# A change to a kernel

A Trainium2 kernel in raw Bass. Each change is traced through the code before it is run; then its result is given, and at the end why.

## The inputs

From the reference program:

~~~python
kernel_name = 'mk_sandwich_d1_jaxref_r8_5b6e8d'
~~~

The reference program's inputs, by name, type and shape:

~~~text
L0_attn_x: float32 [1, 2048, 128]
L0_attn_W_DQ: float32 [128, 32]
L0_attn_W_UQ: float32 [32, 128]
L0_attn_W_QR: float32 [32, 64]
L0_attn_W_DKV: float32 [128, 32]
L0_attn_W_UK: float32 [32, 128]
L0_attn_W_UV: float32 [32, 128]
L0_attn_W_KR: float32 [128, 4]
L0_attn_W_O: float32 [128, 128]
L0_ffn_w1_w: float32 [512, 128]
L0_ffn_w1_s: float32 [512]
L0_ffn_w2_w: float32 [512, 128]
L0_ffn_w2_s: float32 [512]
L0_ffn_h1_w: float32 [512, 512]
L0_ffn_h1_s: float32 [512]
L0_ffn_h2_w: float32 [512, 512]
L0_ffn_h2_s: float32 [512]
L0_ffn_w3_w: float32 [128, 512]
L0_ffn_w3_s: float32 [128]
~~~

## The kernel

This version passes the check below. Parts that the changes do not touch are left out, as marked.

~~~python
from contextlib import ExitStack
import numpy as np
import concourse.bass as bass
from concourse import mybir
F32 = mybir.dt.float32
F32R = mybir.dt.float32r
BF16 = mybir.dt.bfloat16
ALU = mybir.AluOpType
ACT = mybir.ActivationFunctionType
S = 2048
D = 128
H, DH, DR = 16, 8, 4
DQK = DH + DR
LAT = 32
HID = 512
MB = HID // 128
TILE = 512
NT = S // TILE
NB = TILE // 128
KB = S // 128
NQ = H // 4
PARTS = 3
# ... lines 23 to 32 left out
STEPS = steps()
NSTEP = len(STEPS)
LAST = [NB * (t + 1) * (t + 2) // 2 for t in range(NT)]
EDGE = 7
LAG = 2
# ... lines 38 to 46 stand in the diff
            return stack.enter_context(nc.sbuf_tensor(name, shape, dt))
        def sem(name):
            return ctx.enter_context(nc.semaphore(name))
        x_sb = sb("x_sb", [128, KB, D])
        attn = sb("attn", [128, KB, D])
        id_sb = sb("id_sb", [128, 128])
        wo_sb = sb("wo_sb", [128, D])
        sc_sb = sb("sc_sb", [128, 4 * MB + 1])
        w12h = sb("w12h", [128, 2, HID], F32R)
        w12l = sb("w12l", [128, 2, HID], F32R)
        h12h = sb("h12h", [128, 2, MB, HID], F32R)
        h12l = sb("h12l", [128, 2, MB, HID], F32R)
        w3h = sb("w3h", [128, MB, D], F32R)
        w3l = sb("w3l", [128, MB, D], F32R)
        stat = sb("stat", [128, LNB, NB, 6])
# ... lines 62 to 73 stand in the diff
        v_quad = sb("v_quad", [128, KB, 4, VW], stack=att)
        k_st = sb("k_st", [ROWS, NT, 4 * TILE], BF16, stack=att)
        q_st = sb("q_st", [ROWS, NT, 4 * TILE], BF16, stack=att)
        msk = sb("msk", [128, 128], stack=att)
        acc_sb = sb("acc_sb", [128, TILE], stack=att)
        rcp = sb("rcp", [128, NB, 4], stack=att)
        zeros = sb("zeros", [128, NB * 4 * VW], stack=att)
# ... lines 81 to 89 stand in the diff
        tab = sb("tab", [128, NT, 2, TILE], stack=proj)
        c_sb = [sb(f"c{i}_sb", [128, TILE], F32R, stack=proj) for i in range(2)]
        proj.close()
# ... lines 93 to 116 stand in the diff
        id_in = sem("id_in")
        wd_in = sem("wd_in")
        up_in = sem("up_in")
        late_in = sem("late_in")
# ... lines 121 to 124 left out
        stats_done = sem("stats_done")
        stats_seen = sem("stats_seen")
# ... lines 127 to 133 stand in the diff
        down_done = sem("down_done")
        c_hi = sem("c_hi")
# ... lines 136 to 149 left out
        exp_done = sem("exp_done")
        clip_done = sem("clip_done")
        pv_done = sem("pv_done")
        acc_zero = sem("acc_zero")
        acc_out = sem("acc_out")
        accT_done = sem("accT_done")
        rcp_done = sem("rcp_done")
        attn_done = sem("attn_done")
        lo_step = sem("lo_step")
        flag_mm = sem("flag_mm")
        flag_ready = sem("flag_ready")
# ... lines 161 to 167 stand in the diff
        xTh_ready = sem("xTh_ready")
        xTl_ready = sem("xTl_ready")
# ... lines 170 to 200 stand in the diff
        def quads(eng, step, tail):
            for s in range(EDGE):
                step(0, s)
# ... lines 204 to 212 left out
        def _(sp):
# ... lines 214 to 231 left out
            def load_q(quad, t):
                src = qk_dram[t][0, bass.ds(quad, 1)].rearrange("o i d h n -> (o i d) (h n)")
                sp.dma_start(q_st[:, t, :], src.unsqueeze(1).to_broadcast([PARTS * DQK, PARTS, 4 * TILE])).then_inc(q_in[t], 16)
            def load_k(quad, t):
                for i in range(PARTS):
                    src = qk_dram[t][1, bass.ds(quad, 1)].rearrange("o j d h n -> (o d) j (h n)")
# ... lines 238 to 242 left out
            def store_part(t, n, i):
                sp.wait_ge((part0, part1, part2)[i][n], t + 1)
                if n < 2:
                    dst = qk_dram[t][n, :, i, 0:DH]
                else:
                    dst = qk_dram[t][:, :, i, DH:DQK].rearrange("x q d h n -> (x q) d h n")
# ... lines 249 to 255 left out
            sp.dma_start(w_raw[:, 0:2 * HID].rearrange("p (g m) -> p g m", g=2), w12.rearrange("g p m -> p g m")).then_inc(ffnw_in[0], 16)
            sp.dma_start(w_raw[:, 2 * HID:2 * HID + MB * D].rearrange("p (k m) -> p k m", k=MB),
                         w3.rearrange("(k p) m -> p k m", p=128)).then_inc(ffnw_in[0], 16)
            sp.wait_ge(ffnw_split, 4)
            sp.dma_start(w_raw[:, :].rearrange("p (g k m) -> p g k m", g=2, k=MB),
                         h12.rearrange("g (k p) m -> p g k m", p=128)).then_inc(ffnw_in[1], 16)
            with sp.Fori(0, NQ - 1) as q:
                for t in range(NT - 1):
                    sp.wait_ge(scores_done, q * (2 * NSTEP) + 2 * LAST[t])
                    load_q(q + 1, t)
                for c in range(NT):
# ... lines 267 to 277 stand in the diff
            pool.memset(neg_half[:], -0.5).then_inc(filled, 1)
            pool.memset(v_all[:], 1.0).then_inc(filled, 1)
            pool.memset(zeros[:], 0.0).then_inc(filled, 1)
            pool.memset(ones_col[:], 1.0).then_inc(filled, 1)
            pool.wait_ge(filled, 4)
            def inverse_root(nth, slot):
                pool.wait_ge(var_ready, nth + 1)
                pool.tensor_tensor(rstd[:, slot, :], var_eps[:, slot, :], neg_half[:], ALU.pow).then_inc(rstd_ready, 1)
# ... lines 286 to 311 left out
            pool.tensor_copy(w3h[:], raw3).then_inc(ffnw_split, 1)
            pool.wait_ge(ffnw_split, 2)
            pool.tensor_tensor(w12l[:], raw12, w12h[:].bitcast(F32), ALU.subtract).then_inc(ffnw_split, 1)
            pool.tensor_tensor(w3l[:], raw3, w3h[:].bitcast(F32), ALU.subtract).then_inc(ffnw_split, 1)
            pool.wait_ge(ffnw_in[1], 16)
            pool.tensor_copy(h12h[:], rawh).then_inc(ffnw_split, 1)
            pool.wait_ge(ffnw_split, 5)
            pool.tensor_tensor(h12l[:], rawh, h12h[:].bitcast(F32), ALU.subtract).then_inc(ffnw_split, 1)
            with pool.Fori(0, NQ - 1) as q:
# ... lines 321 to 343 stand in the diff
                if n == 0:
                    act.wait_ge(rope_done, t + 1)
                    act.activation(parts[2][t % 2][:, 0, :], rope[2][:], ACT.Copy).then_inc(part0[2], 1)
                else:
                    second_part(2, t)
            def second_part(n, t):
                act.wait_ge(resid0[n], t + 1)
                act.activation(parts[n][t % 2][:, 1, :], resid[n][t % 2][:], ACT.Copy).then_inc(part1[n], 1)
# ... lines 352 to 380 left out
            def exps(q, s):
                t, kb, c0 = STEPS[s]
                wait(act, pv_done, q * NSTEP + (s - PBUF + 1))
                for half in range(2):
                    h = 2 * s + half
                    act.wait_ge(scores_done, q * (2 * NSTEP) + (h + 1))
                    slot = 2 * SLOT[h]
# ... lines 388 to 442 stand in the diff
                for n in range(NB):
                    i = dve.bn_stats(stat[:, slot, n, :], src(n))
                i.then_inc(stats_done, 1)
                dve.wait_ge(stats_done, nth + 1)
                if not isinstance(nth, int):
                    dve.sem_inc(stats_seen, 1)
                for n in range(NB):
                    i = dve.bn_aggr(mv[:, slot, n, :], stat[:, slot, n, :])
                i.then_inc(mv_done, 1)
                dve.wait_ge(mv_done, nth + 1)
                dve.tensor_scalar(var_eps[:, slot, :], mv[:, slot, :, 1], EPS, None, ALU.add).then_inc(var_ready, 1)
            def apply_x(dst, src, nth, slot):
                dve.wait_ge(rstd_ready, nth + 1)
                for n in range(NB):
                    i = dve.tensor_scalar(dst(n), src(n), mv[:, slot, n, 0:1], rstd[:, slot, n:n + 1], ALU.subtract, ALU.mult)
                return i
# ... lines 459 to 470 left out
            def residual(n, t):
                dve.wait_ge(part0[n], t + 1)
                wait(dve, part2[n], t - 1)
                src = ps[:, (B_QC, B_KC)[n], :] if n < 2 else rope[2][:]
# ... lines 475 to 480 left out
            for t in range(NT):
# ... lines 482 to 492 left out
                wait(dve, rope_done, t)
                dve.tensor_tensor(rope[0][:], ps[:, B_RA, :], tab[:, t, 0, :], ALU.mult)
                dve.tensor_tensor(rope[1][:], ps[:, B_RB, :], tab[:, t, 1, :], ALU.mult).then_inc(rope_mul, 1)
# ... lines 496 to 499 left out
            residual(2, NT - 1)
            dve.wait_ge(v_copied, NT)
# ... lines 502 to 507 stand in the diff
                p = p_sb[:, s % PBUF, 2 * half:2 * half + 2, :]
                if kb < NB * t:
# ... lines 510 to 517 left out
            def evacuate(q, t):
                dve.wait_ge(pv_done, q * NSTEP + LAST[t])
                wait(dve, accT_done, q * NT + t)
                dve.tensor_copy(acc_sb[:], ps[:, B_ACC + t % 2, :]).then_inc(acc_out, 1)
            def normalise(q, t):
                dve.wait_ge(accT_done, q * NT + (t + 1))
                bank = ps[:, B_ACC + t % 2, :].rearrange("p (n h v) -> p n h v", n=NB, h=4)
                dve.reciprocal(rcp[:], bank[:, :, :, DH]).then_inc(rcp_done, 1)
# ... lines 526 to 546 stand in the diff
                if s == 5 and not prev:
                    normalise(q - 1, NT - 1)
                if t > 0 and kb == 2:
                    evacuate(q, t - 1)
                if t > 0 and kb == 6:
# ... lines 552 to 624 stand in the diff
                for n in range(NB):
                    i = pe.transpose(ps[:, bank, n * 128:(n + 1) * 128], src(n), id_sb[:])
                return i
            def turn_x(t):
                pe.wait_ge(xn_ready, t + 1)
                wait(pe, xnT_ready, t)
# ... lines 631 to 659 left out
            def scores(q, h):
                s, half = h // 2, h % 2
                t, kb, c0 = STEPS[s]
                if kb == 0 and half == 0:
                    pe.wait_ge(q_in[t], (q + 1) * 16)
                if kb == NB * t and half == 0:
                    pe.wait_ge(k_in[t], (q + 1) * (16 * PARTS))
                wait(pe, exp_done, q * (2 * NSTEP) + SLOT_USED[h])
                for j in range(2):
                    head = (2 * half + j) * TILE
                    key = head + (kb % NB) * 128
                    i = pe.matmul(ps[:, 2 * SLOT[h] + j, c0:], k_st[:, kb // NB, key:key + 128],
                                  q_st[:, t, head + c0:head + TILE], start=True, stop=True)
# ... lines 673 to 678 stand in the diff
                if kb == 0:
                    wait(pe, attn_done, q * NT + (t - 1))
                for j in range(4):
                    i = pe.matmul(ps[32 * j:32 * j + VW, B_ACC + t % 2, c0:], v_quad[:, kb, j, :], p_sb[:, s % PBUF, j, c0:],
                                  start=(kb == 0), stop=(kb == NB * (t + 1) - 1))
                i.then_inc(pv_done, 1)
# ... lines 685 to 690 stand in the diff
                scores(q, 2 * s + 1)
                if s >= LAG:
# ... lines 693 to 695 left out
                t, kb, _ = STEPS[s]
                if s == 5 and not first:
# ... lines 698 to 776 stand in the diff
    import concourse.bacc as bacc
    from concourse.bass_utils import run_bass_kernel_spmd
    a = np.asarray
    content = np.arange(H * DH).reshape(NQ, 4, DH).transpose(0, 2, 1).reshape(-1)
    rope = np.arange(H * DR).reshape(NQ, 4, DR).transpose(0, 2, 1).reshape(-1)
# ... lines 782 to 788 left out
    arrays = {
# ... lines 790 to 792 left out
        "table": np.stack([np.tile(cos[dim], (2, 1)), np.tile(sin[dim], (2, 1))]).astype(np.float32),
# ... lines 794 to 799 left out
"scales": np.concatenate([a(v).reshape(-1, 128) for v in (L0_ffn_w1_s, L0_ffn_w2_s, L0_ffn_h1_s, L0_ffn_h2_s, L0_ffn_w3_s)]).T,
    }
    nc = bacc.Bacc("TRN2", target_bir_lowering=False, num_devices=1)
    ins, args = {}, {}
    for name, v in arrays.items():
        v = np.ascontiguousarray(v)
        ins["in_" + name] = v
        args[name] = nc.dram_tensor("in_" + name, v.shape, F32, kind="ExternalInput").ap()
    args["out"] = nc.dram_tensor("out", (1, S, D), F32, kind="ExternalOutput").ap()
# ... lines 809 to 811 left out
~~~

## The check

Each version is built for the chip and then run in the instruction-level simulator with its race detector on. The run must end, and the outputs must be finite and agree with the reference within bounds. A version can fail by a data race, a semaphore race, a deadlock, NaN or inf, wrong values, a read of memory that it has not written, or a refusal by the build. The simulator fills memory that was never written with NaN and refuses most reads of bytes that still belong to an earlier tile. The race detector takes semaphore waits and drains, with what follows from them, as order. Queue order serves between TensorE's matmuls and transposes, except in the row-tile case below; on another engine it does not order a compute instruction's write after an earlier compute instruction's read, whatever the distance. It also counts as data races, when nothing orders them, two engines on one PSUM bank and 32-partition quadrant, reads included; two matmuls from different row tiles of one tiling mode into one bank and quadrant; and two Pool instructions in which different Q7 cores both read or both write the same 16 partitions, the cores being counted from each operand's start partition. A wait on an engine's compute instruction covers its earlier compute instructions. Most reads of SBUF or PSUM bytes last written under another tensor's name are refused, padding included.

## Change 1, to the kernel above

~~~diff
--- before.py
+++ after.py
@@ -38,9 +38,27 @@
 SLOT = [h % SLOTS for h in range(2 * NSTEP)]
 SLOT_USED = [max(u for u in range(h - 2 * NSTEP, h) if SLOT[u % (2 * NSTEP)] == SLOT[h]) + 1 for h in range(2 * NSTEP)]
 LNB = 4
-LN2_ORDER = [("att", 0), ("att", 1), ("ffn", 0), ("ffn", 1), ("att", 2), ("att", 3), ("ffn", 2), ("ffn", 3)]
+LN2_ORDER = [("att", 0), ("ffn", 0), ("att", 1), ("att", 2), ("ffn", 1), ("ffn", 2), ("att", 3), ("ffn", 3)]
 LN2_NTH = {what: NT + n for n, what in enumerate(LN2_ORDER)}
 LN2_SLOT = {what: (NT + n) % LNB for n, what in enumerate(LN2_ORDER)}
+FFN_PLAN = [("h1", 1, 0), ("h1", 2, 0), ("h1", 3, 0), ("gate", 0, 1), ("up", 0, 1), ("h2", 0, 0), ("gate", 1, 1), ("up", 1, 1),
+            ("h2", 1, 0), ("gate", 2, 1), ("up", 2, 1), ("h2", 2, 0), ("h2", 3, 0), ("gate", 3, 1), ("up", 3, 1),
+            ("down", 0, 0), ("h1", 0, 1)]
+FF_BANKS = 6
+def ffn_counts():
+    signals = {"mm": ("gate", "up", "h1", "h2", "down"), "act": ("gate", "h1", "h2", "down"), "dve": ("gate", "up"),
+               "low": ("h1", "h2"), "u": ("up",)}
+    at, total = {}, {}
+    for kind, tiles in (("first", (1,)), ("mid", (0, 1)), ("last", (0,))):
+        for name, stages in signals.items():
+            n = 0
+            for pos, (stage, m, tile) in enumerate(FFN_PLAN):
+                if tile in tiles:
+                    n += stage in stages
+                    at[kind, name, pos] = n
+            total[kind, name] = n
+    return at, total
+AT, TOTAL = ffn_counts()
 def build(nc, x, wdown, wup, table, ident, mask, wo, w12, h12, w3, scales, out):
     with ExitStack() as ctx:
         def sb(name, shape, dt=F32, stack=ctx):
@@ -62,12 +80,25 @@
         mv = sb("mv", [128, LNB, NB, 2])
         var_eps = sb("var_eps", [128, LNB, NB])
         rstd = sb("rstd", [128, LNB, NB])
-        nb = sb("nb", [128, LNB, NB])
         neg_half = sb("neg_half", [128, NB])
         lo_max = sb("lo_max", [128, 6])
         lo_any = sb("lo_any", [128, 1])
         ones_col = sb("ones_col", [128, 1])
         lo_flag = sb("lo_flag", [1, 1])
+        half_sc = sb("half_sc", [128, 2, MB])
+        split = ExitStack()
+        parts = [[sb(f"part{n}{b}", [128, PARTS, TILE], BF16, stack=split) for b in range(2)] for n in range(3)]
+        resid = [[sb(f"resid{n}{b}", [128, TILE], stack=split) for b in range(2)] for n in range(3)]
+        rope = [sb(f"rope{i}", [128, TILE], stack=split) for i in range(3)]
+        split.close()
+        x1 = sb("x1", [128, KB, D])
+        yb = sb("yb", [128, 2, NB, D])
+        attnT = sb("attnT", [128, TILE])
+        xn2 = sb("xn2", [128, 2, NB, D])
+        xTh = sb("xTh", [128, S], F32R)
+        xTl = sb("xTl", [128, S], F32R)
+        y_sb = sb("y_sb", [128, TILE])
+        o_y = sb("o_y", [128, NB, D])
         att = ExitStack()
         w_raw = sb("w_raw", [128, 2 * MB * HID], stack=att)
         v_all = sb("v_all", [128, KB, NQ, 4 * VW], stack=att)
@@ -81,9 +112,6 @@
         wd_sb = sb("wd_sb", [128, 3 * 128], stack=att)
         up_raw = sb("up_raw", [128, 512], stack=att)
         up_sb = sb("up_sb", [128, 512], F32R, stack=att)
-        parts = [[sb(f"part{n}{b}", [128, PARTS, TILE], BF16, stack=att) for b in range(2)] for n in range(3)]
-        resid = [[sb(f"resid{n}{b}", [128, TILE], stack=att) for b in range(2)] for n in range(3)]
-        rope = [sb(f"rope{i}", [128, TILE], stack=att) for i in range(3)]
         proj = ExitStack()
         xn = sb("xn", [128, KB, D], stack=proj)
         xnT = sb("xnT", [128, 2, TILE], stack=proj)
@@ -93,24 +121,18 @@
         p_sb = sb("p_sb", [128, PBUF, 4, TILE], stack=att)
         att.close()
         ffn = ExitStack()
-        x1 = sb("x1", [128, KB, D], stack=ffn)
-        yb = sb("yb", [128, 2, NB, D], stack=ffn)
-        attnT = sb("attnT", [128, 2, TILE], stack=ffn)
-        xn2 = sb("xn2", [128, 2, NB, D], stack=ffn)
-        xTh = sb("xTh", [128, S], F32R, stack=ffn)
-        xTl = sb("xTl", [128, S], F32R, stack=ffn)
-        g_h = [[sb(f"g{i}{j}h", [128, MB, TILE], F32R, stack=ffn) for j in range(2)] for i in range(2)]
-        g_l = [[sb(f"g{i}{j}l", [128, MB, TILE], F32R, stack=ffn) for j in range(2)] for i in range(2)]
-        g_f = [sb(f"gf{i}", [128, TILE], stack=ffn) for i in range(3)]
-        s_f = [sb(f"sf{i}", [128, TILE], stack=ffn) for i in range(2)]
+        g_h = [sb(f"g{i}h", [128, MB, TILE], F32R, stack=ffn) for i in range(3)]
+        g_l = [sb(f"g{i}l", [128, MB, TILE], F32R, stack=ffn) for i in range(3)]
+        g_f = [sb(f"gf{i}", [128, TILE], stack=ffn) for i in range(4)]
+        t_f = [sb(f"tf{i}", [128, TILE], stack=ffn) for i in range(2)]
+        r_f = [sb(f"rf{i}", [128, TILE], stack=ffn) for i in range(2)]
         u_f = [sb(f"uf{i}", [128, TILE], stack=ffn) for i in range(2)]
-        y_sb = [sb(f"y_sb{i}", [128, TILE], stack=ffn) for i in range(2)]
         ffn.close()
         ps = ctx.enter_context(nc.psum_tensor("ps", [128, 8, TILE], F32))
         B_TR, B_C, B_RA, B_RB, B_QC, B_KC, B_V = 0, 1, 3, 4, 5, 6, 7
         B_ACC = 6
-        B_AT, B_WO, B_T2 = 0, 2, 6
-        FF_BANKS, B_YT = 6, 6
+        B_MID = [7, 6, 6, 6]
+        B_FLAG, B_XT, B_YT = 7, 6, 7
         qk_dram = [nc.dram_tensor(f"qk_parts{t}", [2, NQ, PARTS, DQK, 4, TILE], BF16).ap() for t in range(NT)]
         x_in = [sem(f"x_in{t}") for t in range(NT)]
         tab_in = [sem(f"tab_in{t}") for t in range(NT)]
@@ -127,7 +149,7 @@
         mv_done = sem("mv_done")
         var_ready = sem("var_ready")
         rstd_ready = sem("rstd_ready")
-        nb_ready = sem("nb_ready")
+        scales_ready = sem("scales_ready")
         xn_ready = sem("xn_ready")
         tr_done = sem("tr_done")
         xnT_ready = sem("xnT_ready")
@@ -161,7 +183,9 @@
         at_done = sem("at_done")
         attnT_ready = sem("attnT_ready")
         wo_done = sem("wo_done")
-        yb_ready = sem("yb_ready")
+        y_copied = sem("y_copied")
+        ln_sub = sem("ln_sub")
+        ln_mul = sem("ln_mul")
         x1_ready = sem("x1_ready")
         xn2_ready = sem("xn2_ready")
         t2_done = sem("t2_done")
@@ -170,31 +194,39 @@
         ff_mm = sem("ff_mm")
         ff_act = sem("ff_act")
         ff_dve = sem("ff_dve")
-        gh_ready = sem("gh_ready")
-        g_ready = sem("g_ready")
+        g_low = sem("g_low")
+        u_low = sem("u_low")
         uh_ready = sem("uh_ready")
         yT_done = sem("yT_done")
         o_ready = sem("o_ready")
+        oy_copied = sem("oy_copied")
         o_out = sem("o_out")
         block = ctx.enter_context(nc.Block())
         DOWNS, UPS = 4, 5
         OUTS = 3 * PARTS
         FILLS = 6
-        plan = [("up", a, m, g) for a in range(2) for m in range(MB) for g in range(2)]
-        plan += [("h1", a, m, 0) for a in range(2) for m in range(MB)]
-        plan += [("h2", a, m, 0) for a in range(2) for m in range(MB)]
-        plan += [("down", a, 0, 0) for a in range(2)]
-        reader = []
-        count = {"act": 0, "dve": 0}
-        for stage, a, m, g in plan:
-            e = "dve" if (stage, g) == ("up", 1) else "act"
-            count[e] += 1
-            reader.append((e, count[e]))
-        N_MM, N_ACT, N_DVE = len(plan), count["act"], count["dve"]
-        N_G = 3 * 2 * MB
-        N_GH = 2 * 2 * MB
-        def g_count(stage, a, m):
-            return {"up": 0, "h1": 2 * MB, "h2": 4 * MB}[stage] + a * MB + m + 1
+        def ffn_tiles(eng, segment):
+            segment(-1, "first", None)
+            segment(0, "mid", "first")
+            with eng.Fori(1, NT - 1) as t:
+                segment(t, "mid", "mid")
+            segment(NT - 1, "last", "mid")
+        def products(kind):
+            return [(pos, stage, m) for pos, (stage, m, _) in enumerate(FFN_PLAN) if (kind, "mm", pos) in AT]
+        def base(name, t):
+            return 0 if isinstance(t, int) and t < 0 else t * TOTAL["mid", name] + TOTAL["first", name]
+        def done(name, t, kind, prev, pos, before=False):
+            if not before:
+                return base(name, t) + AT[kind, name, pos] if (kind, name, pos) in AT else None
+            if prev is None or (prev, name, pos) not in AT:
+                return None
+            return base(name, t) - (TOTAL[prev, name] - AT[prev, name, pos])
+        def gelu_buffer(pos):
+            return [p for p, (stage, _, _) in enumerate(FFN_PLAN) if stage in ("h1", "h2")].index(pos) % len(g_f)
+        def earlier(stages, pos, step, n_all):
+            order = [p for p, (stage, _, _) in enumerate(FFN_PLAN) if stage in stages]
+            i = order.index(pos) - step
+            return order[i % n_all], i < 0
         def wait(eng, semaphore, value):
             if not isinstance(value, int) or value > 0:
                 eng.wait_ge(semaphore, value)
@@ -267,11 +299,14 @@
                     sp.wait_ge(scores_done, q * (2 * NSTEP) + 2 * (LAST[NT - 2] + NB * (c + 1)))
                     load_k(q + 1, c)
                 load_q(q + 1, NT - 1)
-            with sp.Fori(0, NT // 2) as u:
-                for a in range(2):
-                    sp.wait_ge(o_ready, u * 2 + a + 3)
-                    sp.dma_start(out.rearrange("o (n p) d -> p (o n) d", p=128)[:, bass.ds((u * 2 + a) * NB, NB), :],
-                                 x1[:, bass.ds((u * 2 + a) * NB, NB), :]).then_inc(o_out, 16)
+            out_t = out.rearrange("o (n p) d -> p (o n) d", p=128)
+            def store(t):
+                sp.dma_start(out_t[:, bass.ds(t * NB, NB), :], x1[:, bass.ds(t * NB, NB), :]).then_inc(o_out, 16)
+            with sp.Fori(0, NT - 1) as t:
+                sp.wait_ge(o_ready, t + 1)
+                store(t)
+            sp.wait_ge(o_ready, NT)
+            store(NT - 1)
             sp.wait_ge(o_out, 16 * NT)
         @block.gpsimd
         def _(pool):
@@ -321,23 +356,45 @@
                 for c in range(NT):
                     pool.wait_ge(pv_done, q * NSTEP + (LAST[NT - 2] + NB * (c + 1)))
                     v_stage(q + 1, c).then_inc(v_in, 1)
-            def add_x1(t):
-                pool.wait_ge(yb_ready, t + 1)
-                pool.tensor_tensor(x1[:, NB * t:NB * (t + 1), :], x_sb[:, NB * t:NB * (t + 1), :], yb[:, t % 2, :, :], ALU.add).then_inc(x1_ready, 1)
-            for nth, what in enumerate(LN2_ORDER):
-                stage, t = what
-                if (stage, t % 2) == ("ffn", 0):
-                    add_x1(t)
-                    add_x1(t + 1)
-                inverse_root(NT + nth, (NT + nth) % LNB)
-            pool.sem_inc(o_ready, 2)
-            with pool.Fori(0, NT // 2) as u:
-                for a in range(2):
-                    tile = u * 2 + a
-                    inverse_root(3 * NT + tile, a)
-                    pool.wait_ge(yb_ready, NT + tile + 1)
-                    o = x1[:, bass.ds(tile * NB, NB), :]
-                    pool.tensor_tensor(o, o, yb[:, a, :, :], ALU.add).then_inc(o_ready, 1)
+            def normalised_add(dst, res, src, y, slot, nth, ready):
+                pool.tensor_tensor(y, src, mv[:, slot, :, 0:1].to_broadcast([128, NB, D]), ALU.subtract).then_inc(ln_sub, 1)
+                pool.wait_ge(ln_sub, nth + 1)
+                pool.tensor_tensor(y, y, rstd[:, slot, :].unsqueeze(2).to_broadcast([128, NB, D]), ALU.mult).then_inc(ln_mul, 1)
+                pool.wait_ge(ln_mul, nth + 1)
+                pool.tensor_tensor(dst, res, y, ALU.add).then_inc(ready, 1)
+            def root(what):
+                inverse_root(LN2_NTH[what], LN2_SLOT[what])
+            def make_x1(t):
+                y, blocks = yb[:, t % 2, :, :], slice(NB * t, NB * (t + 1))
+                pool.wait_ge(rstd_ready, LN2_NTH["att", t] + 1)
+                normalised_add(x1[:, blocks, :], x_sb[:, blocks, :], y, y, LN2_SLOT["att", t], t, x1_ready)
+            root(("att", 0))
+            make_x1(0)
+            root(("ffn", 0))
+            root(("att", 1))
+            make_x1(1)
+            root(("att", 2))
+            root(("ffn", 1))
+            make_x1(2)
+            def gpsimd_segment(t, kind, prev):
+                for pos, stage, m in products(kind):
+                    if stage == "up":
+                        pool.wait_ge(uh_ready, done("u", t, kind, prev, pos))
+                        pool.tensor_tensor(g_l[0][:, m, :], u_f[m % 2][:], g_h[0][:, m, :].bitcast(F32), ALU.subtract).then_inc(u_low, 1)
+                        if isinstance(t, int) and t == 0 and m == 1:
+                            root(("ffn", 3))
+                if kind == "first":
+                    root(("ffn", 2))
+                    root(("att", 3))
+                    make_x1(3)
+                else:
+                    inverse_root(3 * NT + t, 0)
+                if kind == "mid":
+                    pool.wait_ge(rstd_ready, t + (3 * NT + 1))
+                    pool.wait_ge(oy_copied, t + 1)
+                    o = x1[:, bass.ds(t * NB, NB), :]
+                    normalised_add(o, o, o_y[:], o_y[:], 0, t + NT, o_ready)
+            ffn_tiles(pool, gpsimd_segment)
         @block.scalar
         def _(act):
             def rope_part(n, t):
@@ -388,55 +445,33 @@
                     act.activation(p_sb[:, s % PBUF, 2 * half:2 * half + 2, c0:], ps[:, slot:slot + 2, c0:],
                                    ACT.Exp, scale=SCALE).then_inc(exp_done, 1)
             quads(act, exps, lambda: None)
-            def copy_attnT(t):
-                act.wait_ge(at_done, t + 1)
-                wait(act, wo_done, t - 1)
-                act.activation(attnT[:, t % 2, :], ps[:, B_AT + t % 2, :], ACT.Copy).then_inc(attnT_ready, 1)
-            def apply_ln(dst, src, slot):
-                for n in range(NB):
-                    i = act.activation(dst[:, n, :], src[:, n * D:(n + 1) * D], ACT.Identity, bias=nb[:, slot, n:n + 1], scale=rstd[:, slot, n:n + 1])
-                return i
-            def normalise_attn(t):
-                act.wait_ge(nb_ready, t + 1)
-                wait(act, x1_ready, t - 1)
-                apply_ln(yb[:, t % 2], ps[:, B_WO + t, :], LN2_SLOT["att", t]).then_inc(yb_ready, 1)
-            def ffn_input_hi(t):
-                act.wait_ge(t2_done, t + 1)
-                act.activation(xTh[:, t * TILE:(t + 1) * TILE], ps[:, B_T2 + t % 2, :], ACT.Copy).then_inc(xTh_ready, 1)
-            for t in range(NT):
-                copy_attnT(t)
-            for t in (0, 2):
-                normalise_attn(t)
-                normalise_attn(t + 1)
-                ffn_input_hi(t)
-                ffn_input_hi(t + 1)
-            act.sem_inc(ff_act, 1)
-            act.wait_ge(late_in, 48)
-            with act.Fori(0, NT // 2) as u:
-                n_s = n_g = 0
-                for o, (stage, a, m, g) in enumerate(plan):
-                    bank = o % FF_BANKS
-                    if (stage, g) == ("up", 1):
+            act.wait_ge(scales_ready, 1)
+            def scalar_segment(t, kind, prev):
+                for pos, stage, m in products(kind):
+                    if stage == "up":
                         continue
-                    act.wait_ge(ff_mm, u * N_MM + (o + 1))
-                    if stage == "up":
-                        act.wait_ge(ff_dve, u * N_DVE + (1 + max(0, n_s - 1)))
-                        act.activation(s_f[n_s % 2][:], ps[:, bank, :], ACT.Silu, scale=sc_sb[:, m:m + 1]).then_inc(ff_act, 1)
-                        n_s += 1
+                    act.wait_ge(ff_mm, done("mm", t, kind, prev, pos))
+                    bank = ps[:, pos % FF_BANKS, :]
+                    if stage == "gate":
+                        other, before = earlier(("gate",), pos, 2, MB)
+                        used = done("dve", t, kind, prev, other, before)
+                        if used is not None:
+                            act.wait_ge(ff_dve, used)
+                        act.activation(t_f[m % 2][:], bank, ACT.Tanh, scale=half_sc[:, 0, m:m + 1]).then_inc(ff_act, 1)
                     elif stage == "down":
-                        act.activation(y_sb[a][:], ps[:, bank, :], ACT.Copy, scale=sc_sb[:, 4 * MB:4 * MB + 1]).then_inc(ff_act, 1)
+                        if not isinstance(t, int) or t > 0:
+                            act.wait_ge(yT_done, t)
+                        act.activation(y_sb[:], bank, ACT.Copy, scale=sc_sb[:, 4 * MB:4 * MB + 1]).then_inc(ff_act, 1)
                     else:
-                        k = {"h1": 2, "h2": 3}[stage]
-                        gen = {"h1": 1, "h2": 0}[stage]
-                        act.wait_ge(g_ready, u * N_G + (2 * MB + max(0, n_g - 2)))
-                        act.activation(g_f[n_g % 3][:], ps[:, bank, :], ACT.Gelu, scale=sc_sb[:, k * MB + m:k * MB + m + 1])
-                        act.activation(g_h[gen][a][:, m, :], ps[:, bank, :], ACT.Gelu, scale=sc_sb[:, k * MB + m:k * MB + m + 1]).then_inc(ff_act, 1)
-                        n_g += 1
-                for a in range(2):
-                    tile = u * 2 + a
-                    act.wait_ge(nb_ready, NT + tile + 1)
-                    act.wait_ge(o_ready, u * 2 + (a + 1))
-                    apply_ln(yb[:, a], ps[:, B_YT + a, :], a).then_inc(yb_ready, 1)
+                        k, gen = {"h1": (2, 1), "h2": (3, 2)}[stage]
+                        other, before = earlier(("h1", "h2"), pos, len(g_f), 2 * MB)
+                        used = done("low", t, kind, prev, other, before)
+                        if used is not None:
+                            act.wait_ge(g_low, used)
+                        scale = sc_sb[:, k * MB + m:k * MB + m + 1]
+                        act.activation(g_f[gelu_buffer(pos)][:], bank, ACT.Gelu, scale=scale)
+                        act.activation(g_h[gen][:, m, :], bank, ACT.Gelu, scale=scale).then_inc(ff_act, 1)
+            ffn_tiles(act, scalar_segment)
         @block.vector
         def _(dve):
             def stats(src, nth, slot):
@@ -502,6 +537,8 @@
             dve.wait_ge(resid0[1], NT)
             dve.memset(ps[:, B_ACC:B_ACC + 2, :], 0.0).then_inc(acc_zero, 1)
             dve.wait_ge(late_in, 48)
+            dve.tensor_scalar(half_sc[:, 0, :], sc_sb[:, 0:MB], 0.5, None, ALU.mult)
+            dve.scalar_tensor_tensor(half_sc[:, 1, :], sc_sb[:, 0:MB], 0.5, sc_sb[:, MB:2 * MB], ALU.mult, ALU.mult).then_inc(scales_ready, 1)
             def clip(q, s, half):
                 t, kb, c0 = STEPS[s]
                 dve.wait_ge(exp_done, q * (2 * NSTEP) + (2 * s + half + 1))
@@ -526,21 +563,54 @@
                 dve.wait_ge(rcp_done, q * NT + (t + 1))
                 dst = attn[:, NB * t:NB * (t + 1), bass.ds(q * (4 * DH), 4 * DH)].rearrange("p n (h v) -> p n h v", h=4)
                 dve.tensor_tensor(dst, bank[:, :, :, 0:DH], rcp[:].unsqueeze(3).to_broadcast([128, NB, 4, DH]), ALU.mult).then_inc(attn_done, 1)
-            def lo_of_weights():
+            def largest_lo(n):
                 dve.wait_ge(ffnw_split, 6)
                 pieces = [w12l[:, 0, :], w12l[:, 1, :], w3l[:].rearrange("p k m -> p (k m)")]
                 pieces += [h12l[:, g, :, :].rearrange("p k m -> p (k m)") for g in range(2)]
-                for n, w in enumerate(pieces):
-                    i = dve.tensor_reduce(lo_max[:, n:n + 1], w.bitcast(F32), mybir.AxisListType.X, ALU.max, apply_absolute_value=True)
-                i.then_inc(lo_step, 1)
-                dve.wait_ge(lo_step, 1)
+                dve.tensor_reduce(lo_max[:, n:n + 1], pieces[n].bitcast(F32), mybir.AxisListType.X, ALU.max,
+                                  apply_absolute_value=True).then_inc(lo_step, 1)
+            def any_lo():
+                dve.wait_ge(lo_step, 5)
                 dve.tensor_reduce(lo_max[:, 5:6], lo_max[:, 0:5], mybir.AxisListType.X, ALU.max).then_inc(lo_step, 1)
-                dve.wait_ge(lo_step, 2)
+                dve.wait_ge(lo_step, 6)
                 dve.tensor_scalar(lo_any[:], lo_max[:, 5:6], 0.0, None, ALU.is_gt).then_inc(lo_step, 1)
+            def copy_attnT(t):
+                dve.wait_ge(at_done, t + 1)
+                wait(dve, wo_done, t)
+                dve.tensor_copy(attnT[:], ps[:, B_MID[t], :]).then_inc(attnT_ready, 1)
+            def take_y(t):
+                dve.wait_ge(wo_done, t + 1)
+                wait(dve, x1_ready, t - 1)
+                dve.tensor_copy(yb[:, t % 2, :, :].rearrange("p n d -> p (n d)"), ps[:, B_MID[t], :]).then_inc(y_copied, 1)
+                dve.wait_ge(y_copied, t + 1)
+                stats(lambda n: yb[:, t % 2, n, :], LN2_NTH["att", t], LN2_SLOT["att", t])
+            def stats_ffn(t):
+                dve.wait_ge(x1_ready, t + 1)
+                stats(lambda n: x1[:, t * NB + n, :], LN2_NTH["ffn", t], LN2_SLOT["ffn", t])
+            def norm_ffn(t):
+                wait(dve, t2_done, t - 1)
+                apply_x(lambda n: xn2[:, t % 2, n, :], lambda n: x1[:, t * NB + n, :], LN2_NTH["ffn", t], LN2_SLOT["ffn", t]).then_inc(xn2_ready, 1)
+            def ffn_input(t):
+                cols = slice(t * TILE, (t + 1) * TILE)
+                dve.wait_ge(t2_done, t + 1)
+                dve.tensor_copy(xTh[:, cols], ps[:, B_XT, :]).then_inc(xTh_ready, 1)
+                dve.wait_ge(xTh_ready, t + 1)
+                dve.tensor_tensor(xTl[:, cols], ps[:, B_XT, :], xTh[:, cols].bitcast(F32), ALU.subtract).then_inc(xTl_ready, 1)
+            def copy_flag():
+                dve.wait_ge(flag_mm, 1)
+                dve.tensor_copy(lo_flag[:], ps[0:1, B_FLAG, 0:1]).then_inc(flag_ready, 1)
+            vector_extra = {(1, 3 + n): [(largest_lo, n)] for n in range(5)}
+            vector_extra.update({
+                (2, 0): [(any_lo,)], (2, 7): [(copy_flag,)], (2, 8): [(copy_attnT, 0)], (2, 10): [(take_y, 0)],
+                (3, 0): [(stats_ffn, 0)], (3, 1): [(norm_ffn, 0)], (3, 8): [(ffn_input, 0)], (3, 9): [(copy_attnT, 1)],
+                (3, 11): [(take_y, 1)], (3, 12): [(copy_attnT, 2)], (3, 14): [(take_y, 2)], (3, 15): [(stats_ffn, 1)]})
             def vector_step(q, s):
                 t, kb, c0 = STEPS[s]
                 for half in range(2):
                     clip(q, s, half)
+                if isinstance(q, int) and q == NQ - 1:
+                    for what, *args in vector_extra.get((t, kb), []):
+                        what(*args)
                 prev = isinstance(q, int) and q == 0
                 if s == 2 and not prev:
                     evacuate(q - 1, NT - 1)
@@ -552,73 +622,47 @@
                     normalise(q, t - 1)
             def vector_tail():
                 evacuate(NQ - 1, NT - 1)
-                normalise(NQ - 1, NT - 1)
             quads(dve, vector_step, vector_tail)
-            def minus_mean(nth, slot):
-                dve.wait_ge(rstd_ready, nth + 1)
-                dve.scalar_tensor_tensor(nb[:, slot, :], mv[:, slot, :, 0], -1.0, rstd[:, slot, :], ALU.mult, ALU.mult).then_inc(nb_ready, 1)
-            def stats_att(t):
-                dve.wait_ge(wo_done, t + 1)
-                stats(lambda n: ps[:, B_WO + t, n * D:(n + 1) * D], LN2_NTH["att", t], LN2_SLOT["att", t])
-            def stats_ffn(t):
-                dve.wait_ge(x1_ready, t + 1)
-                stats(lambda n: x1[:, t * NB + n, :], LN2_NTH["ffn", t], LN2_SLOT["ffn", t])
-            def norm_ffn(t):
-                wait(dve, t2_done, t - 1)
-                apply_x(lambda n: xn2[:, t % 2, n, :], lambda n: x1[:, t * NB + n, :], LN2_NTH["ffn", t], LN2_SLOT["ffn", t]).then_inc(xn2_ready, 1)
-            def ffn_input_lo(t):
-                dve.wait_ge(xTh_ready, t + 1)
-                cols = slice(t * TILE, (t + 1) * TILE)
-                dve.tensor_tensor(xTl[:, cols], ps[:, B_T2 + t % 2, :], xTh[:, cols].bitcast(F32), ALU.subtract).then_inc(xTl_ready, 1)
-            stats_att(0)
-            stats_att(1)
-            minus_mean(LN2_NTH["att", 0], LN2_SLOT["att", 0])
-            minus_mean(LN2_NTH["att", 1], LN2_SLOT["att", 1])
-            stats_ffn(0)
-            stats_ffn(1)
-            lo_of_weights()
-            norm_ffn(0)
-            norm_ffn(1)
-            stats_att(2)
-            stats_att(3)
-            ffn_input_lo(0)
-            ffn_input_lo(1)
-            minus_mean(LN2_NTH["att", 2], LN2_SLOT["att", 2])
-            minus_mean(LN2_NTH["att", 3], LN2_SLOT["att", 3])
-            stats_ffn(2)
-            stats_ffn(3)
-            norm_ffn(2)
-            norm_ffn(3)
-            ffn_input_lo(2)
-            ffn_input_lo(3)
-            dve.wait_ge(flag_mm, 1)
-            dve.tensor_copy(lo_flag[:], ps[0:1, B_AT, 0:1]).then_inc(flag_ready, 1)
-            dve.sem_inc(ff_dve, 1)
-            with dve.Fori(0, NT // 2) as u:
-                n_g = n_u = 0
-                for o, (stage, a, m, g) in enumerate(plan):
-                    bank = o % FF_BANKS
-                    if (stage, g) == ("up", 1):
-                        full = u_f[n_u % 2]
-                        dve.wait_ge(ff_mm, u * N_MM + (o + 1))
-                        dve.wait_ge(ff_act, u * N_ACT + (1 + reader[o - 1][1]))
-                        dve.scalar_tensor_tensor(full[:], ps[:, bank, :], sc_sb[:, MB + m:MB + m + 1], s_f[n_u % 2][:],
-                                                 ALU.mult, ALU.mult).then_inc(ff_dve, 1)
-                        n_u += 1
-                        dve.wait_ge(ff_dve, u * N_DVE + (1 + n_u))
-                        dve.tensor_copy(g_h[0][a][:, m, :], full[:]).then_inc(uh_ready, 1)
-                        dve.wait_ge(uh_ready, u * N_DVE + n_u)
-                        dve.tensor_tensor(g_l[0][a][:, m, :], full[:], g_h[0][a][:, m, :].bitcast(F32), ALU.subtract).then_inc(g_ready, 1)
+            between = {
+                (-1, 4): [(norm_ffn, 1)], (-1, 7): [(normalise, NQ - 1, NT - 1), (ffn_input, 1)], (-1, 10): [(copy_attnT, 3)],
+                (-1, 16): [(stats_ffn, 2), (norm_ffn, 2), (take_y, 3)],
+                (0, 1): [(ffn_input, 2)], (0, 7): [(stats_ffn, 3)], (0, 10): [(norm_ffn, 3)], (0, 16): [(ffn_input, 3)]}
+            def vector_segment(t, kind, prev):
+                for pos, stage, m in products(kind):
+                    bank = ps[:, pos % FF_BANKS, :]
+                    if stage == "gate":
+                        dve.wait_ge(ff_act, done("act", t, kind, prev, pos))
+                        dve.scalar_tensor_tensor(r_f[m % 2][:], t_f[m % 2][:], 1.0, bank, ALU.add, ALU.mult).then_inc(ff_dve, 1)
+                    elif stage == "up":
+                        dve.wait_ge(ff_mm, done("mm", t, kind, prev, pos))
+                        dve.wait_ge(ff_dve, done("dve", t, kind, prev, pos - 1))
+                        other, before = earlier(("up",), pos, 2, MB)
+                        used = done("u", t, kind, prev, other, before)
+                        if used is not None:
+                            dve.wait_ge(u_low, used)
+                        dve.scalar_tensor_tensor(u_f[m % 2][:], bank, half_sc[:, 1, m:m + 1], r_f[m % 2][:], ALU.mult, ALU.mult).then_inc(ff_dve, 1)
+                        dve.wait_ge(ff_dve, done("dve", t, kind, prev, pos))
+                        dve.tensor_copy(g_h[0][:, m, :], u_f[m % 2][:]).then_inc(uh_ready, 1)
                     elif stage in ("h1", "h2"):
-                        gen = {"h1": 1, "h2": 0}[stage]
-                        dve.wait_ge(ff_act, u * N_ACT + (1 + reader[o][1]))
-                        dve.tensor_tensor(g_l[gen][a][:, m, :], g_f[n_g % 3][:], g_h[gen][a][:, m, :].bitcast(F32), ALU.subtract).then_inc(g_ready, 1)
-                        n_g += 1
-                    elif stage == "down":
-                        tile = u * 2 + a
-                        dve.wait_ge(yT_done, tile + 1)
-                        stats(lambda n: ps[:, B_YT + a, n * D:(n + 1) * D], 3 * NT + tile, a)
-                        minus_mean(3 * NT + tile, a)
+                        gen = {"h1": 1, "h2": 2}[stage]
+                        dve.wait_ge(ff_act, done("act", t, kind, prev, pos))
+                        dve.tensor_tensor(g_l[gen][:, m, :], g_f[gelu_buffer(pos)][:], g_h[gen][:, m, :].bitcast(F32),
+                                          ALU.subtract).then_inc(g_low, 1)
+                    if isinstance(t, int):
+                        for what, *args in between.get((t, pos), []):
+                            what(*args)
+                if kind != "first":
+                    dve.wait_ge(yT_done, t + 1)
+                    if not isinstance(t, int) or t > 0:
+                        dve.wait_ge(o_ready, t)
+                    if kind == "mid":
+                        dve.tensor_copy(o_y[:].rearrange("p n d -> p (n d)"), ps[:, B_YT, :]).then_inc(oy_copied, 1)
+                    stats(lambda n: ps[:, B_YT, n * D:(n + 1) * D], t + 3 * NT, 0)
+            ffn_tiles(dve, vector_segment)
+            last = slice(NB * (NT - 1), NB * NT)
+            apply_x(lambda n: o_y[:, n, :], lambda n: ps[:, B_YT, n * D:(n + 1) * D], 4 * NT - 1, 0).then_inc(ln_mul, 1)
+            dve.wait_ge(ln_mul, 2 * NT)
+            dve.tensor_tensor(x1[:, last, :], x1[:, last, :], o_y[:], ALU.add).then_inc(o_ready, 1)
         @block.tensor
         def _(pe):
             def transpose4(bank, src):
@@ -673,6 +717,8 @@
                 i.then_inc(scores_done, 1)
             def weigh(q, s):
                 t, kb, c0 = STEPS[s]
+                if isinstance(q, int) and q == 0 and s == 0:
+                    pe.wait_ge(acc_zero, 1)
                 pe.wait_ge(clip_done, q * (2 * NSTEP) + (2 * s + 2))
                 if kb == NB * t:
                     pe.wait_ge(v_in, q * NT + (t + 1))
@@ -685,6 +731,32 @@
             def turn(q, t):
                 pe.wait_ge(acc_out, q * NT + (t + 1))
                 transpose4(B_ACC + t % 2, lambda n: acc_sb[:, n * 128:(n + 1) * 128]).then_inc(accT_done, 1)
+            def turn_attn(t):
+                pe.wait_ge(attn_done, (NQ - 1) * NT + t + 1)
+                if B_MID[t] == B_FLAG:
+                    pe.wait_ge(flag_ready, 1)
+                transpose4(B_MID[t], lambda n: attn[:, t * NB + n, :]).then_inc(at_done, 1)
+            def project(t):
+                pe.wait_ge(late_in, 48)
+                pe.wait_ge(attnT_ready, t + 1)
+                for n in range(NB):
+                    i = pe.matmul(ps[:, B_MID[t], n * D:(n + 1) * D], attnT[:, n * 128:(n + 1) * 128], wo_sb[:], start=True, stop=True)
+                i.then_inc(wo_done, 1)
+            def turn_x1(t, bank_free):
+                pe.wait_ge(*bank_free)
+                pe.wait_ge(xn2_ready, t + 1)
+                transpose4(B_XT, lambda n: xn2[:, t % 2, n, :]).then_inc(t2_done, 1)
+            def flag_sum():
+                pe.wait_ge(lo_step, 7)
+                pe.wait_ge(attn_done, (NQ - 1) * NT + 2)
+                pe.matmul(ps[0:1, B_FLAG, 0:1], lo_any[:], ones_col[:], start=True, stop=True).then_inc(flag_mm, 1)
+            def then(semaphore, value, what, *args):
+                pe.wait_ge(semaphore, value)
+                what(*args)
+            tensor_extra = {
+                (2, 7): [(flag_sum,)], (2, 8): [(turn_attn, 0)], (2, 10): [(project, 0)],
+                (3, 8): [(turn_x1, 0, (attn_done, (NQ - 1) * NT + 3))], (3, 9): [(then, xTl_ready, 1, turn_attn, 1)], (3, 11): [(project, 1)],
+                (3, 12): [(then, y_copied, 2, turn_attn, 2)], (3, 14): [(project, 2)]}
             def tensor_step(q, s):
                 first = isinstance(q, int) and q == 0
                 scores(q, 2 * s)
@@ -698,79 +770,78 @@
                     turn(q - 1, NT - 1)
                 if t > 0 and kb == 5:
                     turn(q, t - 1)
+                if isinstance(q, int) and q == NQ - 1:
+                    for what, *args in tensor_extra.get((t, kb), []):
+                        what(*args)
             def tensor_tail():
                 for s in range(NSTEP - LAG, NSTEP):
                     weigh(NQ - 1, s)
-                turn(NQ - 1, NT - 1)
             pe.wait_ge(xnT_ready, NT)
             pe.wait_ge(c_lo, 2 * NT)
             pe.wait_ge(rope_mul, NT)
             pe.wait_ge(resid0[0], NT)
-            pe.wait_ge(acc_zero, 1)
             quads(pe, tensor_step, tensor_tail)
-            pe.wait_ge(attn_done, NQ * NT)
-            for t in range(NT):
-                wait(pe, attnT_ready, t - 1)
-                transpose4(B_AT + t % 2, lambda n: attn[:, t * NB + n, :]).then_inc(at_done, 1)
-                if t == 0:
-                    pe.wait_ge(late_in, 48)
-                pe.wait_ge(attnT_ready, t + 1)
-                for n in range(NB):
-                    i = pe.matmul(ps[:, B_WO + t, n * D:(n + 1) * D], attnT[:, t % 2, n * 128:(n + 1) * 128], wo_sb[:], start=True, stop=True)
-                i.then_inc(wo_done, 1)
-            pe.wait_ge(lo_step, 3)
-            pe.matmul(ps[0:1, B_AT, 0:1], lo_any[:], ones_col[:], start=True, stop=True).then_inc(flag_mm, 1)
-            for t in range(NT):
-                pe.wait_ge(xn2_ready, t + 1)
-                wait(pe, xTl_ready, t - 1)
-                transpose4(B_T2 + t % 2, lambda n: xn2[:, t % 2, n, :]).then_inc(t2_done, 1)
             def product(bank, terms, with_lo):
                 n, last = 0, (4 if with_lo else 2) * len(terms) - 1
                 for ready, wh, wl, ah, al in terms:
                     if ready is not None:
-                        pe.wait_ge(g_ready, ready)
+                        pe.wait_ge(*ready)
                     for w, v in ((wh, ah), (wh, al), (wl, ah), (wl, al))[:4 if with_lo else 2]:
                         i = pe.matmul(ps[:, bank, :], w, v, start=(n == 0), stop=(n == last))
                         n += 1
                 i.then_inc(ff_mm, 1)
-            def ffn_pairs(with_lo):
-                with pe.Fori(0, NT // 2) as u:
-                    for o, (stage, a, m, g) in enumerate(plan):
-                        bank = o % FF_BANKS
-                        if o < FF_BANKS:
-                            pe.wait_ge(ff_act, u * N_ACT + 1)
-                            pe.wait_ge(ff_dve, u * N_DVE + 1)
+            between = {
+                (-1, 7): [(turn, NQ - 1, NT - 1), (turn_x1, 1, (y_copied, 3))], (-1, 10): [(then, xTl_ready, 2, turn_attn, 3)],
+                (-1, 16): [(project, 3)], (0, 0): [(turn_x1, 2, (y_copied, 4))], (0, 16): [(turn_x1, 3, (xTl_ready, 3))]}
+            def tensor_segment(with_lo):
+                def segment(t, kind, prev):
+                    for pos, stage, m in products(kind):
+                        bank = pos % FF_BANKS
+                        here = [p for p, _, _ in products(kind) if p < pos and p % FF_BANKS == bank]
+                        there = [p for p, _, _ in products(prev) if p % FF_BANKS == bank]
+                        if here or there:
+                            p = (here or there)[-1]
+                            name = "dve" if FFN_PLAN[p][0] in ("gate", "up") else "act"
+                            pe.wait_ge({"dve": ff_dve, "act": ff_act}[name], done(name, t, kind, prev, p, not here))
                         else:
-                            engine, n = reader[o - FF_BANKS]
-                            if engine == "act":
-                                pe.wait_ge(ff_act, u * N_ACT + (1 + n))
-                            else:
-                                pe.wait_ge(ff_dve, u * N_DVE + (1 + n))
+                            used = [h for h in range(2 * NSTEP) if SLOT[h] == bank // 2][-1]
+                            pe.wait_ge(exp_done, (NQ - 1) * (2 * NSTEP) + (used + 1))
                         cols = slice(m * 128, (m + 1) * 128)
-                        if stage == "up":
-                            tok = bass.ds((u * 2 + a) * TILE, TILE)
+                        low = base("low", t)
+                        if stage in ("gate", "up"):
+                            g = ("gate", "up").index(stage)
+                            tok = bass.ds((t + 1) * TILE, TILE)
+                            pe.wait_ge(xTl_ready, t + 2)
                             terms = [(None, w12h[:, g, cols], w12l[:, g, cols], xTh[:, tok], xTl[:, tok])]
                         elif stage == "h1":
-                            terms = [(u * N_G + g_count("up", a, k), h12h[:, 0, k, cols], h12l[:, 0, k, cols],
-                                      g_h[0][a][:, k, :], g_l[0][a][:, k, :]) for k in range(MB)]
+                            terms = [((u_low, base("u", t) + (k + 1)) if m == 0 else None, h12h[:, 0, k, cols], h12l[:, 0, k, cols],
+                                      g_h[0][:, k, :], g_l[0][:, k, :]) for k in range(MB)]
                         elif stage == "h2":
-                            terms = [(u * N_G + g_count("h1", a, k), h12h[:, 1, k, cols], h12l[:, 1, k, cols],
-                                      g_h[1][a][:, k, :], g_l[1][a][:, k, :]) for k in range(MB)]
+                            terms = [((g_low, low + k) if m == 0 else None, h12h[:, 1, k, cols], h12l[:, 1, k, cols],
+                                      g_h[1][:, k, :], g_l[1][:, k, :]) for k in range(MB)]
                         else:
-                            terms = [(u * N_G + g_count("h2", a, k), w3h[:, k, :], w3l[:, k, :],
-                                      g_h[0][a][:, k, :], g_l[0][a][:, k, :]) for k in range(MB)]
+                            h2 = [p for p, (s, _, _) in enumerate(FFN_PLAN) if s == "h2"]
+                            terms = [((g_low, low + AT[kind, "low", h2[k]]), w3h[:, k, :], w3l[:, k, :],
+                                      g_h[2][:, k, :], g_l[2][:, k, :]) for k in range(MB)]
                         product(bank, terms, with_lo)
-                    for a in range(2):
-                        pe.wait_ge(ff_act, u * N_ACT + (1 + reader[N_MM - 2 + a][1]))
-                        pe.wait_ge(yb_ready, NT + u * 2)
-                        transpose4(B_YT + a, lambda n: y_sb[a][:, n * 128:(n + 1) * 128]).then_inc(yT_done, 1)
+                        if isinstance(t, int):
+                            for what, *args in between.get((t, pos), []):
+                                what(*args)
+                    if kind != "first":
+                        down = FFN_PLAN.index(("down", 0, 0))
+                        pe.wait_ge(ff_act, done("act", t, kind, prev, down))
+                        if isinstance(t, int) and t == 0:
+                            pe.wait_ge(attn_done, NQ * NT)
+                        else:
+                            pe.wait_ge(mv_done, 3 * NT + t)
+                        transpose4(B_YT, lambda n: y_sb[:, n * 128:(n + 1) * 128]).then_inc(yT_done, 1)
+                return segment
             pe.wait_ge(flag_ready, 1)
-            pe.wait_ge(xTl_ready, NT)
             flag = pe.value_load(lo_flag[0:1, 0:1].bitcast(mybir.dt.int32))
             with pe.If(flag != 0):
-                ffn_pairs(True)
+                ffn_tiles(pe, tensor_segment(True))
             with pe.Else():
-                ffn_pairs(False)
+                ffn_tiles(pe, tensor_segment(False))
 def kernel(L0_attn_x, L0_attn_W_DQ, L0_attn_W_UQ, L0_attn_W_QR, L0_attn_W_DKV, L0_attn_W_UK, L0_attn_W_UV,
            L0_attn_W_KR, L0_attn_W_O, L0_ffn_w1_w, L0_ffn_w1_s, L0_ffn_w2_w, L0_ffn_w2_s, L0_ffn_h1_w, L0_ffn_h1_s,
            L0_ffn_h2_w, L0_ffn_h2_s, L0_ffn_w3_w, L0_ffn_w3_s):
~~~

### Trace

1. Hunks in order.
 - LN2_ORDER is reordered; FFN_PLAN and the count tables are new, and FF_BANKS moves to module level.
 - SBUF: `split` (parts, resid, rope) closes, then x1, yb, attnT, xn2, xTh, xTl, y_sb and o_y lie on its bytes. `att` and then `ffn` start above them. g_h/g_l become three generations; t_f and r_f are new.
 - PSUM: B_MID=[7,6,6,6], B_FLAG=7, B_XT=6, B_YT=7.
 - Semaphores: scales_ready, y_copied, ln_sub, ln_mul, g_low, u_low and oy_copied are new.
 - SP stores one tile per trip. Pool does normalise-and-add and the up-path low parts. ACT does Tanh, Gelu and down.
 - DVE and PE get hooks in the last quad (`vector_extra`, `tensor_extra`) and between FFN products (`between`).
 - The final `turn` and `normalise` of quad NQ-1, tile 3, move from the tails to hook (-1,7). The waits `attn_done, NQ*NT` and `xTl_ready, NT` before the FFN are removed.

2. Split overlay. parts takes 6*3072=18432 bytes, resid 12288 and rope 6144, so 36864. The new tensors take 8192+4096+2048+4096+8192+8192+2048+2048=38912. The first new write is `take_y(0)` into yb at (2,10) of the last quad. The part stores to qk_dram must land before the k_st/q_st loads, and those precede scores. Stage order separates the two uses.

3. Last-quad PSUM. The flag uses bank 7 at (2,7) after `attn_done, (NQ-1)*NT + 2`, so tile 1's accumulator has been normalised. `turn_attn(0)` waits flag_ready, `project(0)` is at (2,10), and `take_y(0)` reads bank 7 in DVE step (2,10). Does tile 3's first `weigh` into bank 7 come too early? It waits clip_done of step (3,0), and that clip follows take_y on DVE, whose copy is already waited through y_copied. Ordered.

4. Bank 6 in tile 3. `turn_x1(0)` at (3,8) waits attn_done for tile 2, normalised at kb 6. `turn_attn(1)` waits xTl_ready 1; `turn_attn(2)` waits y_copied 2; `turn_x1(1)` waits y_copied 3; tile 3's `turn_attn` waits xTl_ready 2. Each occupant waits for its predecessor's last reader.

5. Cycles among the hooks. DVE (2,7) waits flag_mm from PE (2,7), which waits lo_step 7 from DVE (2,0). DVE (2,8) waits at_done of PE (2,8), which waits flag_ready of DVE (2,7). PE (2,10) waits attnT_ready of DVE (2,8). DVE's statistics order (att0, ffn0, att1, att2, ffn1, ffn2, att3, ffn3) equals LN2_ORDER and Pool's root order. `norm_ffn(2)` at (-1,16) needs root ffn2, which Pool runs after the last up at pos 14. No cycle.

6. FFN counts. "first" has gate/up at 3,4,6,7,9,10,13,14 and h1 at 16: 9 mm, 5 act, 8 dve, 4 u, 1 low. "mid" has 17 mm. `base("mm",0)`=9 and `done` adds AT, so trip 0 starts at 10. t=1 gives 26. Consistent.

7. The `ffn` overlay on `att`. `ffn` offsets: g_h 0–24576, g_l –49152, g_f –57344, t_f –61440, r_f –65536, u_f –69632. `att` order is w_raw 16384, v_all 1024*VW, v_quad 256*VW, k_st 16384, q_st 16384, msk 512, acc_sb 2048, rcp 64, zeros 64*VW. So acc_sb starts at 49664+1280*VW. VW's definition is left out.

8. Can VW be bounded? The ones column at index DH=8 requires VW at least 9. The Trainium skill's SBUF page gives 224 KiB active with about 208 KiB (212992) usable. The common part is 63256+38912=102168. `att` up to up_sb is 69504+1344*(VW-9), and the `proj` peak is 8192+4096+16384+4096=32768. The total is 204440+1344*(VW-9). VW=15 gives 212504, which fits; VW=16 gives 213848, which does not. VW=32 would have overflowed even the earlier kernel (233336). So a build that fits that budget has VW from 9 to 15, and acc_sb starts between 61184 and 68864, below 69632. The natural DH+1=9 puts acc_sb at 61184–63232, under t_f[1] (59392–61440) and r_f[0] (61440–63488). VW=15 puts its head under u_f[1].

9. Is acc_sb still live when those are written? `vector_tail` runs `evacuate(NQ-1, NT-1)`, which writes acc_sb. PE's reader is now `(-1, 7): [(turn, NQ - 1, NT - 1), ...]`, after the products at pos 3, 4, 6 and 7. DVE at pos 3 runs `scalar_tensor_tensor(r_f[m % 2][:], t_f[m % 2][:], 1.0, bank, ...)` with m=0, waiting only `ff_act` 1, that is, Tanh after product 3. `turn` waits only `acc_out`. For VW=9, DVE's r_f[0] write therefore lands on acc_sb with no edge to the later transposes.

10. Does any wait close it? PE pos 4, 6 and 7 use banks 4, 0 and 1, with no earlier "first" product on those banks, so they wait exp_done and xTl_ready, not ff_dve. DVE's pos 3 waits nothing of accT_done. The write and the read are concurrent. For VW=15, u_f[1] at DVE pos 7 waits ff_mm of pos 7, which PE signals before `turn`: also unordered. ACT's t_f[1] write at pos 6 waits ff_mm and ff_dve, not accT_done either.

11. What shows. If the write lands first, the transpose reads bytes named r_f0; if later, a write under an outstanding read. Product 3, Tanh and the gate span roughly the same time as products 3 to 7, so either is possible, but the missing edge exists on every schedule.

12. rcp at 63232 lies in r_f[0] too, but `normalise` comes after pos 4 has read r_f[0], on DVE with its own wait. It adds nothing certain.

13. Other places. bn_stats on bank 7 and B_YT reuse is guarded by `mv_done, 3*NT+t`. `scalar_tensor_tensor` at the gate has one PSUM tensor input; legal. half_sc is covered by scales_ready.

14. Ranking. The moved `turn` reads acc_sb while `ffn` buffers on the same bytes are written unordered. The forecast is a data race, and a space refusal only if VW is 16. The remaining doubt is the hidden VW and the exact usable size.

Verdict before the run: it fails with a data race (chance of passing: 27 in 100).

### Result

The version failed with a data race.

~~~text
RaceCondition: Single-core race (core 0)
WRITE(rf0) without proper synchronization with prior op READ(acc_sb) which is PE instruction #1442, but this WRITE is only synchronized with PE instructions through #1435.
Prior Instruction I-4741 :  PE Matmult wait:S[acc_out]>=16 out=[dt.float32@ps_set+3584:[[4096, 128], [1, 128]]] in=[dt.float32@id_sb_set:[[128, 128], [1, 128]], dt.float32@acc_sb_set:[[512, 128], [1, 128]]] start_tensor_calc=True stop_tensor_calc=True is_transpose=True tile_size=(128, 128) tile_position=(0, 0) 
Current Instruction I-2305 : DVE TensorScalarPtr wait:S[ff_act]>=1 out=[dt.float32@rf0_set:[[512, 128], [1, 512]]] in=[dt.float32@tf0_set:[[512, 128], [1, 512]], 1, dt.float32@ps_set+1536:[[4096, 128], [1, 512]]] op0=AluOpType.add reverse0=False op1=AluOpType.mult reverse1=False apply_transpose=False is_tensor_scalar_addr=False is_scalar_tensor_tensor=True is_tensor_tensor_scan=False negate_second_output=False  update:S[ff_dve]++1
~~~

## Trying a fix

Step 9 found it: `WRITE(rf0)` is DVE's first gate product, waiting only `ff_act` 1; `READ(acc_sb)`, PE #1442, is a transpose of `turn` at hook (-1,7), beyond #1435. The repair must give `acc_sb`, and `rcp` used by the same hook, bytes outside the `ffn` overlay.

~~~diff
--- before.py
+++ after.py
@@ -87,4 +87,6 @@
         lo_flag = sb("lo_flag", [1, 1])
         half_sc = sb("half_sc", [128, 2, MB])
+        acc_sb = sb("acc_sb", [128, TILE])
+        rcp = sb("rcp", [128, NB, 4])
         split = ExitStack()
         parts = [[sb(f"part{n}{b}", [128, PARTS, TILE], BF16, stack=split) for b in range(2)] for n in range(3)]
@@ -107,6 +109,4 @@
         q_st = sb("q_st", [ROWS, NT, 4 * TILE], BF16, stack=att)
         msk = sb("msk", [128, 128], stack=att)
-        acc_sb = sb("acc_sb", [128, TILE], stack=att)
-        rcp = sb("rcp", [128, NB, 4], stack=att)
         zeros = sb("zeros", [128, NB * 4 * VW], stack=att)
         wd_sb = sb("wd_sb", [128, 3 * 128], stack=att)
~~~

Both tensors get bytes that no overlay shares, so the late `turn` and `normalise` can run beside FFN products. The 2112 bytes leave `att` and join the common part, so the `att` peak total is unchanged. Later `att` tensors shift down and more of `p_sb` falls under FFN buffers, but its last PE reads precede the first product, whose `ff_mm` the writers follow. A second fault hidden by the first is the main risk. Chance of passing: 76 in 100.

The patched version passed the check.

The pass confirms the overlay as the fault; the patched version was not run on a chip. The patch cures it and adds no wait. The two tensors stop sharing 2112 bytes with FFN buffers, but the change's overlap stays. The `rcp` move was not tested alone: step 12 saw nothing certain there. The try's "must" is too strong: putting the last `turn` back in `tensor_tail` would also order the read, at the cost of part of the change.

## Why change 1 failed

The rule is the message's: a write must be ordered after a prior read. The two lists overlaid before the change too, but there the last `turn` stood in `tensor_tail`, and `pe.wait_ge(attn_done, NQ * NT)` preceded every FFN product. The Trainium skill's architecture overview calls unsynchronised concurrent access a real hazard between engines, so a chip could transpose overwritten sums (not run).

The trace in hindsight. The forecast was right. Step 9 decided it, resting on the offsets of step 7, which recount correctly, as do the sums of step 8.

Step 1 is false in placing `o_y` on the bytes of `split`: x1 to `y_sb` take exactly its 36864 bytes, so `o_y` starts just past them.

Step 2 is false in "The first new write is `take_y(0)`": `copy_attnT(0)` writes `attnT` earlier, at (2,8).

Step 10 is false in saying that ACT's `t_f[1]` write at pos 6 "waits ff_mm and ff_dve". With `prev` None, `done` returns None there, so it waits only `ff_mm`. The conclusion stands.

Steps 7 to 9 rest on the left-out VW. The tensors that the message names meet only for VW of 9 or 10, which removes the doubt over a space refusal at 16. The timing remark in step 11 is a guess.

To carry over. When a change moves a phase's last read later, into the next phase, compute the byte ranges of the overlaid allocations and check that each write of the next phase on those bytes is ordered after that read.
